# A change to a kernel

A Trainium2 kernel in raw Bass. Each change is traced through the code before it is run; then its result is given, and at the end why.

## The kernel

This version passes the check below. Parts that the changes do not touch are left out, as marked.

~~~python
import concourse.bass as bass
from concourse import mybir
from contextlib import ExitStack
import math
def gps_layer_kernel(nc, x, src, dst, W1, b1, W2, b2, W_qk, b_qk, W_v, b_v, gamma, beta, attention_mask, wr, br,
                     w1, fb1, w2, fb2, out):
    f32, bf16, i32, i16 = mybir.dt.float32, mybir.dt.bfloat16, mybir.dt.int32, mybir.dt.int16
    ALU, ACT, AX = mybir.AluOpType, mybir.ActivationFunctionType, mybir.AxisListType
    ds = bass.ds
    P = 128
    N, D = x.shape
    F = W1.shape[1]
    HID = w1.shape[1]
    E = src.shape[0]
    TILES = math.ceil(N / P)
    LAST = N - (TILES - 1) * P
    KD, KH = D // P, HID // P
    HALF = 8
    PAIR = 2 * HALF
    PAIRS = 4 * math.ceil(math.ceil(E / (PAIR * P)) / 4)
# ... lines 21 to 42 left out
    with ctx:
# ... lines 44 to 49 left out
        xs = sb("xs", [P, TILES, D])
# ... lines 51 to 57 left out
        rstd = sb("rstd", [P, TILES])
        nmr = sb("nmr", [P, TILES])
# ... lines 60 to 74 left out
        sm = sb("sm", [P, 64])
# ... lines 76 to 78 left out
        def carve(*dims, dt=f32, start=None):
            if start is not None:
                at[0] = start
            n = math.prod(dims)
            words = n if dt != bf16 else n // 2
            v = arena[:, at[0]:at[0] + words]
            at[0] += words
            assert at[0] <= ARENA, at[0]
            if dt != f32:
                v = v.bitcast(dt)
            names = " ".join("abcd"[:len(dims)])
            sizes = {"abcd"[i]: dims[i] for i in range(len(dims))}
            return v if len(dims) == 1 else v.rearrange(f"p ({names}) -> p {names}", **sizes)
        oh_r = carve(OH_BUFS, UNIT * PAIR, SUB, dt=bf16, start=0)
        oh_q = carve(OH_BUFS, UNIT * PAIR, SUBS * WIN, dt=bf16)
        wide_r = carve(2, HALF, SUB, dt=bf16, start=0)
        wide_q = carve(2, HALF, SUBS * TILES, dt=bf16)
        r_of = carve(CHUNKS)
        q_of = carve(CHUNKS)
        q_rel = carve(CHUNKS)
        xnA = carve(XN_BUFS, D)
        xTA = carve(2, D)
        zeros_b = carve(SUBS * (TILES + WIN), dt=bf16)
        cols_row = carve(PAIRS // UNIT)[0:1, :].bitcast(i32)
        ones_row = carve(P)[0:1, :]
        statsA = carve(GROUP, 6)
        mean2, ssq, dif = carve(GROUP), carve(GROUP), carve(GROUP)
        iota_n = carve(P)
        assert at[0] <= ARENA - PAIRS - SUBS * TILES
        ring = carve(2 * PAIR, F, start=0)
        S = carve(2, HALF, P)
        after_S = at[0]
        Wk = carve(KD, D)
# ... lines 112 to 118 stand in the diff
        Gs = carve(KD, D)
        GT = carve(KD, D)
        lam = carve(KD, D)
        bvrow = carve(D)
        bqb = carve(KD, P)
        fw1 = carve(KD, HID, start=after_S)
        fw2 = carve(KH, D)
        xnD = gW1[:, :, :].rearrange("p k f -> p (k f)")
        x1 = carve(D)
        ln = carve(D)
        base = carve(D)
        aggs = carve(F)
        H = carve(KH, P)
        T3 = H[:, KH - 3:KH, :]
        ones_m = carve(P, start=0)
        lower = carve(P)
        gt = carve(TILES)
        eq = carve(TILES)
        colsum = carve(TILES)
        BITS = 3
        CAND = (1 << BITS) - 1
        ROUNDS = [(b, min(BITS, 31 - b)) for b in range(0, 31, BITS)][::-1]
        part = carve(CAND)
        cand = carve(CAND)
        steps_of = carve(len(ROUNDS), CAND)
        reach = carve(CAND, TILES)
        ws = carve(TILES)
        before = carve(TILES)
        selw = carve(TILES)
        zer = carve(TILES)
        selection_end = at[0]
        accf = acc[:, 0:TILES, :].rearrange("p t f -> p (t f)")
        src_rows_i = accf[:, 0:ROW].bitcast(i32)
        src_rows = accf[:, ROW:2 * ROW]
        dst_rows_i = accf[:, 2 * ROW:3 * ROW].bitcast(i32)
        dst_rows = accf[:, 3 * ROW:4 * ROW]
        HG = GROUP // 2
        STEPS = TILES // HG
        acc_slots = TILES * F // (HG * D)
        arena_slots = (ARENA - selection_end) // (HG * D)
        SLOTS = acc_slots + arena_slots
        in_acc = accf.rearrange("p (s j d) -> p s j d", s=acc_slots, j=HG)
# ... lines 161 to 166 stand in the diff
        steps32 = carve(SUBS * TILES, start=ARENA - PAIRS - SUBS * TILES)
        stats = sb("stats", [P, 6])
        stats2 = sb("stats2", [P, 2, 6])
        mv = sb("mv", [P, 2])
        bank = [ctx.enter_context(nc.psum_tensor(f"bank{i}", [P, 512], f32)) for i in range(8)]
        visit_sum = [bank[0], bank[1]]
        pT, pK, pE, pG = bank[2], bank[3], bank[4], bank[5]
        pY1, pY = bank[3], bank[4]
        pH = [bank[5], bank[6]]
        pDeg = bank[7]
        ramp2 = bank[7][:, 0:2 * P]
        s_tail_zero = sem("x_tail_zeroed")
        s_xtail = sem("x_tail_loaded")
        s_x = [sem(f"x_group_loaded{g}") for g in range(GROUPS)]
        s_pad = sem("edge_padding_set")
        s_dst = sem("dst_rows_loaded")
        s_src = sem("src_rows_loaded")
        s_w1 = sem("W1_loaded")
        s_small = sem("small_inputs_loaded")
        s_const = sem("constants_made")
# ... lines 187 to 228 left out
        s_mxn = sem("mix_xn_ready")
# ... lines 230 to 233 left out
        s_mb = sem("mix_bias_ready")
        s_mE = sem("mix_exps_ready")
        s_mET = sem("mix_exps_transposed")
        s_mEe = sem("mix_exps_evacuated")
        s_mG = sem("mix_sums_ready")
        s_mu = sem("mix_sums_added")
        s_mch2 = sem("mix_sum_chain")
# ... lines 241 to 279 left out
        def control_words(engine_type, g, first, n):
            _, words = nc.values_load_multi_w_load_instructions(
                ctl[0:1, ds(g, 1), first:first + n].rearrange("p a c -> p (a c)"), engines=[engine_type], min_val=0,
# ... lines 283 to 292 left out
        def extra_steps(eng, engine_type, g, word):
            begin = nc.values_load(ctl[0:1, ds(g, 1), 3:4].rearrange("p a c -> p (a c)"), engines=[engine_type],
# ... lines 295 to 299 left out
        def _(sp):
# ... lines 301 to 309 left out
            def load_x(g):
                tiles = slice(g * GROUP, min((g + 1) * GROUP, TILES - 1))
                sp.dma_start(xs[:, tiles, :], x_tiles[:, tiles, :]).then_inc(s_x[g], 16)
# ... lines 313 to 318 left out
            sp.dma_start(xs[0:LAST, TILES - 1, :], x[(TILES - 1) * P:N, :]).then_inc(s_xtail, 16)
# ... lines 320 to 331 left out
            with sp.Fori(0, GROUPS) as g:
                sp.wait_ge(s_scaled, g + 1)
                sp.dma_start(table_t[0][:, ds(g * GROUP, GROUP), :], acc[:, ds(g * GROUP, GROUP), :]).then_inc(s_tab1, 16)
            with sp.Fori(0, TILES) as t:
                sp.wait_ge(s_fin, t + 1)
                sp.dma_start(table_t[1][:, ds(t, 1), :], acc[:, ds(t, 1), :]).then_inc(s_tab2, 16)
# ... lines 338 to 340 left out
            sp.sem_inc(s_basew, 16)
            with sp.Fori(0, TILES) as t:
                sp.wait_ge(s_base, t + 1)
                sp.dma_start(base_t[:, ds(t, 1), :], base.rearrange("p (a d) -> p a d", a=1)).then_inc(s_basew, 16)
# ... lines 345 to 352 left out
            for j in range(STEPS):
# ... lines 354 to 357 left out
                else:
                    sp.dma_start(out_t[:, j * HG:TILES - 1, :], slots[j % SLOTS][:, 0:HG - 1, :])\
                      .then_inc(s_to[j % SLOTS], 16)
                    sp.dma_start(out[(TILES - 1) * P:N, :], slots[j % SLOTS][0:LAST, HG - 1, :])\
# ... lines 362 to 368 left out
        def _(pool):
            pool.memset(dst_rows_i[0:PAIRS, EDGES_IN_LAST:ROW], PAD_NODE).then_inc(s_pad, 1)
            pool.memset(src_rows_i[0:PAIRS, EDGES_IN_LAST:ROW], 0).then_inc(s_pad, 1)
            pool.memset(xs[:, TILES - 1, :], 0.0).then_inc(s_tail_zero, 1)
# ... lines 373 to 387 left out
            def xn_of_group(g, first):
                pool.wait_ge(s_rstd, g + 1)
                for j in range(0, GROUP, 2):
                    n = g * GROUP + j
                    if not (first and j < XN_BUFS):
                        pool.wait_ge(s_TA, n - (1 if j < 2 else XN_BUFS - 1))
                    pool.tensor_tensor(xnA[:, j % XN_BUFS, :], xs[:, ds(n, 1), :].rearrange("p a d -> p (a d)"),
                                       bc(rstd[:, ds(n, 1)], [P, D]), ALU.mult).then_inc(s_xrA, 1)
                    pool.wait_ge(s_xrA, g * (GROUP // 2) + (j // 2 + 1))
                    pool.tensor_tensor(xnA[:, j % XN_BUFS, :], xnA[:, j % XN_BUFS, :], bc(nmr[:, ds(n, 1)], [P, D]),
                                       ALU.add).then_inc(s_xnA[0], 1)
            xn_of_group(0, True)
            with pool.Fori(1, GROUPS) as g:
                xn_of_group(g, False)
            sets = PAIRS // SETS
            def next_indices(gg):
                pool.tensor_copy(idx_now[:, gg % 2, :], src_idx[:, gg * SETS * PAIR:(gg + 1) * SETS * PAIR])\
                    .then_inc(s_idx, 1)
            def gather_layer(layer):
                for gg in range(sets):
                    pool.wait_ge(s_idx, layer * sets + gg + 1)
                    for i in range(SETS):
                        for h in range(2):
                            pool.wait_ge(s_sum[layer][h], gg * SETS + i + 1)
                            quarter = 2 * (i % 2) + h
                            for k in range(HALF):
                                c = i * PAIR + h * HALF + k
                                pool.indirect_dma_start(
                                    ring[:, quarter * HALF + k, :], None, table[layer],
                                    bass.IndirectOffsetOnAxis(ap=idx_now[:, gg % 2, c:c + 1], axis=0),
                                ).then_inc(s_gath[quarter][k // 2], 16)
                        if i == 1 and gg + 1 < sets:
                            next_indices(gg + 1)
# ... lines 421 to 428 left out
        def _(act):
# ... lines 430 to 437 left out
            def tile_a(g, j, first):
                n = g * GROUP + j
                if not (first and j < XN_BUFS):
                    act.wait_ge(s_TA, n - (1 if j < 2 else XN_BUFS - 1))
                act.activation(xnA[:, j % XN_BUFS, :], xs[:, ds(n, 1), :].rearrange("p a d -> p (a d)"), ACT.Identity,
                               bias=nmr[:, ds(n, 1)], scale=rstd[:, ds(n, 1)]).then_inc(s_xnA[1], 1)
            def tile_b(g, j, first):
                n = g * GROUP + j
                act.wait_ge(s_TA, n + 1)
                if not (first and j < 2):
                    act.wait_ge(s_hA, n - 1)
                act.activation(xTA[:, j % 2, :], bank[2 + j % 2][:, 0:D], ACT.Copy).then_inc(s_TAe, 1)
            def tile_c(g, j):
                n = g * GROUP + j
                act.wait_ge(s_hA, n + 1)
                act.activation(acc[:, ds(n, 1), :].rearrange("p a d -> p (a d)"), bank[4 + j % 2][:, 0:F],
                               ACT.Copy).then_inc(s_hAe, 1)
            def deviations(g):
                act.wait_ge(s_mvA, g + 1)
                act.activation(rstd[:, ds(g * GROUP, GROUP)], ssq, ACT.Sqrt, bias=epscol[:, 0:1],
                               scale=1.0 / D).then_inc(s_sdA, 1)
            def group(g, first, last):
                act.wait_ge(s_rstd, g + 1)
                for j in range(GROUP + 1):
                    if j < GROUP and j % 2 == 0:
                        tile_a(g, j + 1, first)
                    if j < GROUP:
                        tile_b(g, j, first)
                    if j >= 1:
                        tile_c(g, j - 1)
                    if j == GROUP // 3 and not last:
                        deviations(g + 1)
            deviations(0)
            group(0, True, False)
            with act.Fori(1, DEG_GROUPS) as g:
                group(g, False, False)
            act.wait_ge(s_deg, 1)
            for j in range(SUBS):
                last = act.activation(dinv[j * SUB:(j + 1) * SUB, :], pDeg[0:SUB, j:SUBS * TILES:SUBS], ACT.Sqrt, bias=1.0)
            last.then_inc(s_sq, 1)
            with act.Fori(DEG_GROUPS, GROUPS - 1) as g:
                group(g, False, False)
            group(GROUPS - 1, False, True)
            act.wait_ge(s_small, 16 * 11)
            act.wait_ge(s_tab1, 16 * GROUPS)
            act.dma_start(Wk, W_qk[1].rearrange("(k p) e -> p k e", p=P)).then_inc(s_mz, 16)
# ... lines 484 to 506 stand in the diff
            act.wait_ge(s_m3, 2)
            act.activation(sm[:, 34:36], sm[:, 32:34], ACT.Sqrt, bias=epscol[:, 0:1]).then_inc(s_m2, 1)
            act.wait_ge(s_m1, 4)
            act.activation(Pmix[:, :, :].rearrange("p k d -> p (k d)"), pG[:, :], ACT.Copy).then_inc(s_m2, 1)
            act.wait_ge(s_mixed, 1)
            with act.Fori(0, TILES) as t:
                act.activation(xnD, xs[:, ds(t, 1), :].rearrange("p a d -> p (a d)"), ACT.Identity,
                               bias=nmr[:, ds(t, 1)], scale=rstd[:, ds(t, 1)]).then_inc(s_dxn, 1)
                act.wait_ge(s_dT, t + 1)
                act.activation(T3.rearrange("p k n -> p (k n)"), pT[:, 0:3 * P], ACT.Copy).then_inc(s_dTe, 1)
                act.wait_ge(s_var, t + 1)
                act.activation(sm[:, 40:41], mv[:, 1:2], ACT.Sqrt, bias=epscol[:, 0:1]).then_inc(s_sd, 1)
                act.wait_ge(s_lT, t + 1)
                act.activation(T3[:, 0:KD, :].rearrange("p k n -> p (k n)"), pT[:, 0:D], ACT.Copy).then_inc(s_lTe, 1)
                for half in range(2):
                    act.wait_ge(s_h, t * 2 + (half + 1))
                    for k in range(half * (KH // 2), (half + 1) * (KH // 2)):
                        last = act.activation(H[:, k, :], pH[half][:, (k % 4) * P:(k % 4 + 1) * P],
                                              ACT.Gelu_apprx_tanh, bias=fb1col[:, k:k + 1])
                    last.then_inc(s_H, 1)
        @block.tensor
        def _(pe):
# ... lines 529 to 552 left out
            def transposes_a(g, j, first):
                n = g * GROUP + j
                pe.wait_ge(s_xnA[j % 2], g * (GROUP // 2) + (j // 2 + 1))
                if not (first and j < 2):
# ... lines 557 to 561 left out
            def h1_a(g, j, first):
                n = g * GROUP + j
                pe.wait_ge(s_TAe, n + 1)
                if not (first and j < 2):
# ... lines 566 to 570 left out
            def first_columns(g):
                _, words = nc.values_load_multi_w_load_instructions(
                    cols_row[0:1, ds(g * UNITS, UNITS)], engines=[mybir.EngineType.PE], min_val=0,
                    max_val=(1 << 31) - 1)
                cols = []
                for w in words:
                    w = pe.snap(w)
                    for col in (w & 0xFFFF, w >> 16):
                        cols.append(pe.snap(nc.s_assert_within(
                            pe.snap(col), 0, SUBS * (TILES - 1),
                            skip_runtime_bounds_check_because="the kernel's own table of columns holds no other")))
                return cols
            def degrees_of_unit(g, i, cols):
                pe.wait_ge(s_oh, g * UNITS + (i + 1))
                windows_of = [pDeg[0:SUB, ds(cols[i * UNIT + k], SUBS * WIN)] for k in range(UNIT)]
# ... lines 586 to 589 left out
            def group(g, first, windows):
                for j in range(GROUP + 1):
                    if j < GROUP:
                        transposes_a(g, j, first)
                    if windows and j == 0:
                        cols = first_columns(g)
                    if j >= 1:
                        h1_a(g, j - 1, first)
                    if windows and j > GROUP - UNITS:
                        degrees_of_unit(g, j - 1 - (GROUP - UNITS), cols)
            def degrees_in_full(gg, first, last_gg):
                for par in range(2):
                    pe.wait_ge(s_oh, gg * 2 + par + 1)
                    for c in range(HALF):
                        last = nc.tensor.matmul(pDeg[0:SUB, 0:SUBS * TILES], wide_r[:, par, c, :], wide_q[:, par, c, :],
                                                start=(first and par == 0 and c == 0),
                                                stop=(last_gg and par == 1 and c == HALF - 1))
# ... lines 607 to 609 left out
            with pe.If(span < WIN):
                nc.tensor.matmul(pDeg[0:SUB, 0:SUBS * (TILES + WIN)], zeros_b[:, 0:SUB], zeros_b, start=True, stop=False)
                group(0, True, True)
                with pe.Fori(1, DEG_GROUPS) as g:
# ... lines 614 to 616 left out
            with pe.Else():
                group(0, True, False)
                with pe.Fori(1, DEG_GROUPS) as g:
                    group(g, False, False)
                degrees_in_full(0, True, False)
                with pe.Fori(1, PAIRS - 1) as gg:
                    degrees_in_full(gg, False, False)
                degrees_in_full(PAIRS - 1, False, True)
                pe.wait_ge(s_ohu, 2 * PAIRS)
                pe.sem_inc(s_deg, 1)
            with pe.Fori(DEG_GROUPS, GROUPS) as g:
                group(g, False, False)
            def sum_half(h, quarter, gg1, before):
                for k in range(HALF):
                    if k in before:
                        before[k]()
                    if k % 2 == 0:
                        pe.wait_ge(s_gath[quarter][k // 2], gg1)
                    last = nc.tensor.matmul(visit_sum[h][:, 0:F], S[:, h, k, :], ring[:, quarter * HALF + k, :],
                                            start=(k == 0), stop=(k == HALF - 1))
                return last
            def visit(layer, gg1, g1, quarter, before):
                h = quarter % 2
                pe.wait_ge(s_S[layer][h], g1)
                sum_half(h, quarter, gg1, before).then_inc(s_sum[layer][h], 1)
            def extra_visits(layer, gg1, g, par, word):
                with pe.If(word > 0):
                    for h, (begin, windows) in enumerate(extra_steps(pe, mybir.EngineType.PE, g, word)):
                        with pe.Fori(0, windows) as i:
                            pe.wait_ge(s_xS[layer], begin + i + 1)
# ... lines 647 to 653 stand in the diff
                last.then_inc(s_mT, 1)
            def mix_keys(t, e):
                if e == 0:
                    pe.wait_ge(s_mTe, t + 1)
                for k in range(KD):
                    last = nc.tensor.matmul(pK[:, e * P:(e + 1) * P], Wk[:, k, e * P:(e + 1) * P], xT[:, k, :],
                                            start=(k == 0), stop=(k == KD - 1))
                if e == KD - 1:
                    last.then_inc(s_mK, 1)
            def mix_2(t):
                pe.wait_ge(s_mE, t + 1)
# ... lines 665 to 696 stand in the diff
                    last = nc.tensor.transpose(pT[:, k * D + c * P:k * D + (c + 1) * P], Gs[:, c, k * P:(k + 1) * P],
                                               ident[:, :])
            last.then_inc(s_m1, 1)
            for c in range(KD):
                for k in range(KD):
                    last = nc.tensor.transpose(pK[:, c * D + k * P:c * D + (k + 1) * P], Wq[:, k, c * P:(c + 1) * P],
                                               ident[:, :])
            last.then_inc(s_m1, 1)
            pe.wait_ge(s_m2, 1)
            for c in range(KD):
                for k in range(KD):
# ... lines 708 to 715 stand in the diff
                    last = nc.tensor.matmul(pG[:, k * D:(k + 1) * D], WqT[:, c, k * P:(k + 1) * P], lam[:, c, :],
                                            start=(c == 0), stop=(c == KD - 1))
            last.then_inc(s_m1, 1)
            for c in range(KD):
                last = nc.tensor.matmul(pT[:, 0:D], bqb[:, c, :], lam[:, c, :], start=(c == 0), stop=(c == KD - 1))
# ... lines 721 to 727 stand in the diff
                pe.wait_ge(s_dxn, t + 1)
                pe.wait_ge(s_aggs, t + 1)
                nc.tensor.transpose(pT[:, 0:P], aggs, ident[:, :])
                for k in range(KD):
                    last = nc.tensor.transpose(pT[:, (k + 1) * P:(k + 2) * P], xnD[:, k * P:(k + 1) * P], ident[:, :])
                last.then_inc(s_dT, 1)
            def ff_mixed(t):
                pe.wait_ge(s_dTe, t + 1)
                nc.tensor.matmul(pY1[:, 0:D], T3[:, 0, :], gW2[:, :], start=True, stop=False)
                for k in range(KD):
                    last = nc.tensor.matmul(pY1[:, 0:D], T3[:, k + 1, :], Pmix[:, k, :], start=False,
                                            stop=(k == KD - 1))
                last.then_inc(s_y1, 1)
            def ff_2(t):
                pe.wait_ge(s_ln, t + 1)
                for k in range(KD):
                    last = nc.tensor.transpose(pT[:, k * P:(k + 1) * P], ln[:, k * P:(k + 1) * P], ident[:, :])
                last.then_inc(s_lT, 1)
            def ff_hidden(t, half):
                if half == 0:
# ... lines 748 to 761 left out
            with pe.Fori(0, PAIRS // 2) as gg:
                for par in range(2):
                    g = gg * 2 + par
                    gg1 = pe.snap(gg * 32 + (32 + 32 * (PAIRS // 2)))
                    g1 = pe.snap(g + 1)
                    flags, extra = control_words(mybir.EngineType.PE, g, 1, 2)
                    (t0, f0), (t1, f1) = (stage(pe, flags, k) for k in range(2))
                    extra_visits(1, gg1, g, par, extra)
# ... lines 770 to 772 left out
                    visit(1, gg1, g1, 2 * par,
                          {1: lambda: of_tile(f1, ff_3, t1, 0), 4: lambda: of_tile(f1, ff_3, t1, 1),
                           6: lambda: of_tile(f0, ff_1, t0)})
                    visit(1, gg1, g1, 2 * par + 1,
# ... lines 777 to 784 left out
            with pe.Fori(tend, TILES) as t:
# ... lines 786 to 800 left out
        def _(dve):
# ... lines 802 to 815 left out
            def stats_of_group(g):
# ... lines 817 to 819 left out
                for j in range(GROUP):
                    last = dve.bn_stats(statsA[:, j, :],
                                        xs[:, ds(g * GROUP + j, 1), :].rearrange("p a d -> p (a d)"))
# ... lines 823 to 829 left out
                dve.scalar_tensor_tensor(dif, dif, float(D) / 4, dif, ALU.mult, ALU.mult)\
# ... lines 831 to 833 left out
            def scales_of_group(g):
                dve.wait_ge(s_sdA, g + 1)
                gs = ds(g * GROUP, GROUP)
                dve.reciprocal(rstd[:, gs], rstd[:, gs]).then_inc(s_rcpA, 1)
                dve.wait_ge(s_rcpA, g + 1)
                dve.scalar_tensor_tensor(nmr[:, gs], mean2, -0.5, rstd[:, gs],
                                         ALU.mult, ALU.mult).then_inc(s_rstd, 1)
# ... lines 841 to 865 left out
            link(dve.tensor_scalar(low_row, m_r, float(SUBS), None, ALU.mult))
            dve.sem_inc(s_zero, 1)
            low2 = low_row.rearrange("p (u k) -> p u k", k=UNIT)
            dve.scalar_tensor_tensor(cols_row, low2[:, :, 1], 65536.0, low2[:, :, 0], ALU.mult, ALU.add)
# ... lines 870 to 872 left out
            dve.sem_inc(s_win, 1)
# ... lines 874 to 888 left out
            def one_hots(kinds, cols, chunks):
                for to, of, width in kinds:
                    last = dve.tensor_tensor(
                        to, bc(steps32[:, 0:width].rearrange("p (a n) -> p a n", a=1), [P, chunks, width]),
                        bc(of[:, cols].rearrange("p (c a) -> p c a", a=1), [P, chunks, width]), ALU.is_equal)
                last.then_inc(s_oh, 1)
            def unit(g, i, first):
                if not (first and i < OH_BUFS):
                    dve.wait_ge(s_ohu, g * UNITS + (i if i == 0 else i - 3))
                one_hots(((oh_r[:, i % OH_BUFS], r_of, SUB), (oh_q[:, i % OH_BUFS], q_rel, SUBS * WIN)),
                         ds((g * UNITS + i) * (UNIT * PAIR), UNIT * PAIR), UNIT * PAIR)
            def in_full(gg, first):
                for par in range(2):
                    if not first:
                        dve.wait_ge(s_ohu, gg * 2 + par - 1)
                    one_hots(((wide_r[:, par], r_of, SUB), (wide_q[:, par], q_of, SUBS * TILES)),
                             ds(gg * PAIR + par * HALF, HALF), HALF)
            def group(g, first):
                for i in range(UNITS):
                    if i == (2 if first else 0):
                        stats_of_group(g + 1)
                    unit(g, i, first)
                    if i == UNITS - 3:
                        scales_of_group(g + 1)
            def control_table():
# ... lines 914 to 932 left out
                link(dve.scalar_tensor_tensor(tmp_r, flag_r, 128.0, rel_r, ALU.mult, ALU.add))
                link(dve.scalar_tensor_tensor(done_w, tmp_r[:, 0:PAIRS + 1], 256.0, tmp_r[:, 1:PAIRS + 2], ALU.mult,
# ... lines 935 to 947 left out
                link(dve.scalar_tensor_tensor(both_r, cnt2[:, :, 1], 256.0, cnt2[:, :, 0], ALU.mult, ALU.add))
                link(dve.tensor_tensor(both_r, both_r, some_r, ALU.mult))
                link(dve.tensor_copy(words(2, PAIRS), both_r))
                link(dve.tensor_tensor(steps_r, cnt2[:, :, 0], cnt2[:, :, 1], ALU.add))
                link(dve.scalar_tensor_tensor(steps_r, steps_r, 2.0, some_r, ALU.add, ALU.mult))
# ... lines 953 to 962 left out
            with dve.Else():
# ... lines 964 to 969 left out
                with dve.Fori(1, PAIRS) as gg:
                    in_full(gg, False)
            def scale(g):
                gs = slice(g * GROUP, (g + 1) * GROUP)
                dve.wait_ge(s_hAe, (g + 1) * GROUP)
                dve.tensor_tensor(acc[:, gs, :], acc[:, gs, :],
                                  bc(dinv[:, gs].rearrange("p (t a) -> p t a", a=1), [P, GROUP, F]),
                                  ALU.mult).then_inc(s_scaled, 1)
# ... lines 978 to 985 left out
            for g in range(DEG_GROUPS + 1, GROUPS):
                if g > DEG_GROUPS + 1:
                    stats_of_group(g)
                scale(scaled)
                scaled += 1
                scales_of_group(g)
            for g in range(scaled, GROUPS):
                scale(g)
# ... lines 994 to 996 left out
            link(dve.memset(Gs, 0.0))
            dve.wait_ge(s_small, 16 * 11)
            dve.wait_ge(s_tab1, 16 * GROUPS)
            for layer in range(2):
                for h in range(2):
                    dve.sem_inc(s_sum[layer][h], 2)
            def build(g, h, turn, base):
                return dve.scalar_tensor_tensor(
                    S[:, h], bc(dst_of[:, ds(g * PAIR + h * HALF, HALF)].rearrange("p (c a) -> p c a", a=1), [P, HALF, P]),
                    base, bc(ramp2[:, ds(turn, P)].rearrange("p (a n) -> p a n", a=1), [P, HALF, P]),
                    ALU.subtract, ALU.is_equal)
            def build_main(layer, g, h, turn):
                build(g, h, turn, base_col[:, ds(g * 2 + h, 1)]).then_inc(s_S[layer][h], 1)
            def add(h, t, turn):
                for k, mask in enumerate((from_base, below_base)):
                    a = acc[:, ds(t + k, 1), :].rearrange("p a f -> p (a f)")
                    last = dve.scalar_tensor_tensor(a, visit_sum[h][:, 0:F], mask[:, ds(turn, 1)], a, ALU.mult, ALU.add)
# ... lines 1014 to 1017 left out
            def extra_visits(layer, g, at_places, word):
                with dve.If(word > 0):
                    for h, (begin, windows) in enumerate(extra_steps(dve, mybir.EngineType.DVE, g, word)):
                        tile, turn = at_places[h]
                        base = sm[:, 61:62]
                        dve.tensor_copy(base, base_col[:, ds(g * 2 + h, 1)]).then_inc(s_xb[layer], 1)
                        dve.wait_ge(s_xb[layer], begin + 1)
                        dve.sem_inc(s_passed, 1)
                        with dve.Fori(0, windows) as i:
                            build(g, h, turn, base).then_inc(s_xS[layer], 1)
                            dve.wait_ge(s_xsum[layer], begin + i + 1)
                            here = nc.s_assert_within(
                                tile + i, 0, TILES - 1,
                                skip_runtime_bounds_check_because="a window begins at or below a node of the graph")
                            add(h, here, turn).then_inc(s_xfl[layer], 1)
                            dve.wait_ge(s_xfl[layer], begin + i + 1)
                            dve.tensor_scalar(base, base, float(P), None, ALU.add).then_inc(s_xb[layer], 1)
                            dve.wait_ge(s_xb[layer], begin + i + 2)
                            dve.sem_inc(s_passed, 1)
                        dve.memset(S[:, h], 0.0).then_inc(s_xS[layer], 1)
                        dve.sem_inc(s_xfl[layer], 1)
            def first_builds(layer):
                now, = control_words(mybir.EngineType.DVE, 0, 0, 1)
                for h, (_, turn) in enumerate(places(dve, now)):
                    build_main(layer, 0, h, turn)
            def finish_layer_1(t):
                a = acc[:, ds(t, 1), :].rearrange("p a f -> p (a f)")
                di = dinv[:, ds(t, 1)]
                dve.scalar_tensor_tensor(a, a, di, b1row[:, :], ALU.mult, ALU.add).then_inc(s_fin0, 1)
                dve.wait_ge(s_fin0, t + 1)
                dve.tensor_scalar(a, a, 0.0, di, ALU.max, ALU.mult).then_inc(s_fin, 1)
            def mix_1(t, n):
                k = [0]
                def step(ins):
                    k[0] += 1
# ... lines 1053 to 1058 stand in the diff
                step(dve.tensor_tensor(sm[:, 30:32], sm[:, 28:30], sm[:, 16:18], ALU.max))
                dve.tensor_tensor(sm[:, 20:22], sm[:, 16:18], sm[:, 30:32], ALU.subtract)
# ... lines 1061 to 1077 stand in the diff
                t0, f0 = stage(dve, flags, 0)
# ... lines 1079 to 1086 stand in the diff
                if n is not None:
                    mix_1(g, n)
                dve.wait_ge(s_fl[0][0], g1)
                add_main(0, 1, at_places[1], g3)
# ... lines 1091 to 1105 stand in the diff
                last = dve.tensor_scalar(Gs[:, c, :], Gs[:, c, :], sm[:, 18 + c:19 + c], None, ALU.mult)
            last.then_inc(s_m3, 1)
            dve.tensor_copy(bqb, bc(sm[:, 12:14].rearrange("p (k a) -> p k a", a=1), [P, KD, P]))
            dve.wait_ge(s_m1, 3)
            link(dve.tensor_tensor(lam, pE[:, :].rearrange("p (c d) -> p c d", c=KD),
                                   bc(bvrow.rearrange("p (a d) -> p a d", a=1), [P, KD, D]), ALU.add))
            for c in range(KD):
                link(dve.bn_stats(stats2[:, c, :], lam[:, c, :]))
                link(dve.bn_aggr(mv[:, :], stats2[:, c, :]))
# ... lines 1115 to 1122 stand in the diff
            link(dve.tensor_tensor(sm[:, 36:38], sm[:, 36:38], sm[:, 34:36], ALU.mult))
            link(dve.tensor_tensor(sm[:, 36:38], sm[:, 10:12], sm[:, 36:38], ALU.subtract))
            for c in range(KD):
# ... lines 1126 to 1139 stand in the diff
            first_builds(1)
            with dve.Fori(tend, TILES) as t:
                finish_layer_1(t)
            dve.wait_ge(s_tab2, 16 * TILES)
            class Chain:
                PER = 7
                def __init__(self, k=0):
                    self.k = k
                def step(self, t, ins):
                    self.k += 1
                    assert self.k <= Chain.PER
                    ins.then_inc(s_dch, 1)
                    dve.wait_ge(s_dch, t * Chain.PER + self.k)
            def ff_1(t, ch):
                ch.step(t, dve.tensor_scalar(aggs, acc[:, ds(t, 1), :].rearrange("p a f -> p (a f)"), dinv[:, ds(t, 1)],
                                             None, ALU.mult))
                dve.sem_inc(s_aggs, 1)
                ch.step(t, dve.tensor_tensor(x1, xs[:, ds(t, 1), :].rearrange("p a f -> p (a f)"), crow[:, :],
                                             ALU.add))
                dve.sem_inc(s_passed, 1)
            def ff_norm(t, ch):
# ... lines 1161 to 1163 left out
                dve.sem_inc(s_passed, 1)
# ... lines 1165 to 1167 left out
                dve.tensor_scalar(ln, x1, mv[:, 0:1], sm[:, 41:42], ALU.subtract, ALU.mult).then_inc(s_ln, 1)
            def ff_route(t, ch):
# ... lines 1170 to 1173 left out
                ch.step(t, dve.tensor_tensor_reduce(out=x1, in0=ln, in1=wrrow[:, :], scale=1.0, scalar=0.0,
                                                    op0=ALU.mult, op1=ALU.add, accum_out=sm[:, 42:43]))
                ch.step(t, dve.tensor_tensor(sm[:, 43:44], sm[:, 42:43], brcol[:, :], ALU.add))
                dve.tensor_copy(wts[:, ds(t, 1)], sm[:, 43:44])
                assert ch.k == Chain.PER
            def ff_3(t):
                rows = xs[:, ds(t, 1), :].rearrange("p a f -> p (a f)")
# ... lines 1181 to 1183 left out
                dve.tensor_scalar(rows, rows, sm[:, 43:44], None, ALU.mult).then_inc(s_wd, 1)
# ... lines 1185 to 1187 left out
            def pair_of_layer_2(g, last=False):
                g1, g3 = (g + 1, g + 3) if isinstance(g, int) else (dve.snap(g + 1), dve.snap(g + 3))
# ... lines 1190 to 1199 left out
                if not last:
                    build_main(1, g1, 0, turns[0])
# ... lines 1202 to 1205 left out
                dve.wait_ge(s_fl[1][0], g1)
                add_main(1, 1, at_places[1], g3)
                if not last:
                    dve.wait_ge(s_fl[1][1], g1)
                    build_main(1, g1, 1, turns[1])
            pair_of_layer_2(0)
            with dve.Fori(1, PAIRS - 1) as g:
# ... lines 1213 to 1219 left out
            def prepare_selection():
# ... lines 1221 to 1228 left out
                link(dve.tensor_scalar(sm[:, 57:58], lower[:, LAST:LAST + 1], 1.0, 3.0e38, ALU.subtract, ALU.mult))
            def leftover(t, before):
                ch = Chain()
                ff_1(t, ch)
                if before is not None:
                    ff_3(before)
                ff_norm(t, ch)
                ff_route(t, ch)
                if before is None:
                    prepare_selection()
            leftover(tend, None)
            with dve.If(tend + 1 < TILES):
                with dve.Fori(tend + 1, TILES) as t:
# ... lines 1242 to 1246 left out
            link(dve.tensor_tensor(wts[:, TILES - 1:TILES], wts[:, TILES - 1:TILES], lower[:, LAST:LAST + 1], ALU.mult))
            link(dve.tensor_tensor(wts[:, TILES - 1:TILES], wts[:, TILES - 1:TILES], sm[:, 57:58], ALU.add))
            link(dve.memset(key_i, 0))
            link(dve.tensor_scalar(eq, wts[:, :], 0.0, 0.0, ALU.is_ge, ALU.add, accum_out=part[:, 0:1]))
            dve.sem_inc(s_part, 1)
            dve.wait_ge(s_cnt, 1)
            link(dve.tensor_scalar(sm[:, 55:56], bank[2][:, 0:1], float(KSEL), None, ALU.is_ge))
            link(dve.tensor_scalar(sm[:, 58:59], sm[:, 55:56], 2.0, -1.0, ALU.mult, ALU.add))
            link(dve.tensor_scalar(sm[:, 56:57], sm[:, 55:56], float(KSEL - (N - KSEL + 1)), float(N - KSEL + 1),
                                   ALU.mult, ALU.add))
            link(dve.tensor_scalar(ws, wts[:, :], sm[:, 58:59], None, ALU.mult))
            link(dve.tensor_tensor(ws[:, TILES - 1:TILES], ws[:, TILES - 1:TILES], lower[:, LAST:LAST + 1], ALU.mult))
            link(dve.tensor_tensor(ws[:, TILES - 1:TILES], ws[:, TILES - 1:TILES], sm[:, 57:58], ALU.add))
            for i, (b, n) in enumerate(ROUNDS):
# ... lines 1261 to 1263 left out
                for c in range(m):
                    last = dve.tensor_scalar(reach[:, c, :], ws, cand[:, c:c + 1], 0.0, ALU.is_ge, ALU.add,
                                             accum_out=part[:, c:c + 1])
                last.then_inc(s_part, 1)
                dve.wait_ge(s_cnt, i + 2)
                link(dve.tensor_scalar(cand[:, 0:m], bank[2][:, 0:m], sm[:, 56:57], 0.0, ALU.is_ge, ALU.add,
                                       accum_out=rb))
                link(dve.tensor_scalar(add_i, rb, float(1 << b), None, ALU.mult))
                link(dve.tensor_tensor(key_i, key_i, add_i, ALU.bitwise_or))
            link(dve.tensor_scalar(key, key, sm[:, 58:59], None, ALU.mult))
            thr = key
            link(dve.tensor_scalar(gt, wts[:, :], thr, 0.0, ALU.is_gt, ALU.add, accum_out=sm[:, 51:52]))
            link(dve.memset(colsum, 0.0))
            link(dve.tensor_scalar(eq, wts[:, :], thr, None, ALU.is_equal))
            dve.sem_inc(s_part, 1)
            dve.wait_ge(s_cnt, 2 + len(ROUNDS))
            link(dve.tensor_copy(colsum, bank[2][:, 0:TILES]))
            link(dve.tensor_tensor_scan(before, colsum, zer, 0.0, ALU.add, ALU.add))
            link(dve.tensor_tensor(before, before, colsum, ALU.subtract))
            link(dve.tensor_tensor(before, before, bank[3][:, 0:TILES], ALU.add))
            link(dve.tensor_scalar(sm[:, 59:60], bank[4][:, 0:1], -1.0, float(KSEL), ALU.mult, ALU.add))
            link(dve.scalar_tensor_tensor(selw, before, sm[:, 59:60], eq, ALU.is_lt, ALU.mult))
            link(dve.tensor_tensor(selw, selw, gt, ALU.add))
            for i in range(STEPS):
                dve.wait_ge(s_tl[i % SLOTS], 16 * (i // SLOTS + 1))
                for j in range(HG):
                    t = i * HG + j
                    last = dve.scalar_tensor_tensor(slots[i % SLOTS][:, j, :], xs[:, t, :], selw[:, t:t + 1],
                                                    slots[i % SLOTS][:, j, :], ALU.mult, ALU.add)
# ... lines 1293 to 1315 left out
~~~

## The check

Each version is built for the chip and then run in the instruction-level simulator with its race detector on. The run must end, and the outputs must be finite and agree with the reference within bounds. A version can fail by a data race, a semaphore race, a deadlock, NaN or inf, wrong values, a read of memory that it has not written, or a refusal by the build. The simulator fills memory that was never written with NaN and refuses most reads of bytes that still belong to an earlier tile.

## Change 1, to the kernel above

~~~diff
--- before.py
+++ after.py
@@ -112,7 +112,7 @@
         Wv = carve(KD, D)
         Wq = carve(KD, D)
         WqT = carve(KD, D)
-        xn = carve(D)
+        xn2 = carve(2, D)
         xT = carve(KD, P)
         ET = carve(KD, P)
         En = carve(KD, P)
@@ -161,6 +161,8 @@
         in_arena = arena[:, ARENA - arena_slots * HG * D:ARENA].rearrange("p (s j d) -> p s j d", s=arena_slots, j=HG)
         slots = [in_acc[:, i] for i in range(acc_slots)] + [in_arena[:, i] for i in range(arena_slots)]
         rng = sm[:, 0:4]
+        factors = [sm[:, 22:24], sm[:, 44:46]]
+        totals = [sm[:, 26:28], sm[:, 46:48]]
         rrow = accf[0:1, 4 * ROW:4 * ROW + 26 * PAIRS].rearrange("p (r n) -> p r n", r=13)
         low_row = rrow[:, 5, PAIRS:2 * PAIRS]
         low_of = carve(PAIRS, start=ARENA - PAIRS)
@@ -484,23 +486,23 @@
             act.dma_start(Wq, W_qk[0].rearrange("(k p) e -> p k e", p=P)).then_inc(s_mz, 16)
             act.dma_start(Wv, W_v.rearrange("(k p) e -> p k e", p=P)).then_inc(s_mz, 16)
             act.dma_start(bvrow, row(b_v)).then_inc(s_mz, 16)
-            def mix(t, n):
-                act.wait_ge(s_mG, t + 1)
-                act.activation(xn, xs[:, ds(t, 1), :].rearrange("p a d -> p (a d)"), ACT.Identity,
-                               bias=nmr[:, ds(t, 1)], scale=rstd[:, ds(t, 1)]).then_inc(s_mxn, 1)
+            def mix(t, of, n):
+                factor, total = factors[of], totals[of]
                 act.wait_ge(s_mT, t + 1)
                 act.activation(xT.rearrange("p k n -> p (k n)"), pT[:, 0:D], ACT.Copy).then_inc(s_mTe, 1)
                 act.wait_ge(s_mb, t + 1)
-                act.activation(sm[:, 22:24], sm[:, 20:22], ACT.Exp)
+                act.activation(factor, sm[:, 20:22], ACT.Exp)
                 for k in range(KD):
                     last = act.activation(ET[:, k, 0:n], pK[:, k * P:k * P + n], ACT.Exp, bias=sm[:, 24 + k:25 + k],
-                                          accum_out=sm[:, 26 + k:27 + k])
+                                          accum_out=total[:, k:k + 1])
                 last.then_inc(s_mE, 1)
                 act.wait_ge(s_mET, t + 1)
                 act.activation(En.rearrange("p k n -> p (k n)"), pE[:, 0:D], ACT.Copy).then_inc(s_mEe, 1)
-            with act.Fori(0, TILES - 1) as t:
-                mix(t, P)
-            mix(TILES - 1, LAST)
+            with act.Fori(0, TILES // 2 - 1) as m:
+                for of in range(2):
+                    mix(m * 2 + of, of, P)
+            mix(TILES - 2, 0, P)
+            mix(TILES - 1, 1, LAST)
             for i, (dsts, srcs) in enumerate(((GT, pT), (WqT, pK))):
                 act.wait_ge(s_m1, i + 1)
                 act.activation(dsts.rearrange("p k d -> p (k d)"), srcs[:, :], ACT.Copy).then_inc(s_m2, 1)
@@ -647,7 +649,7 @@
                             sum_half(h, 2 * par + h, gg1, {}).then_inc(s_xsum[layer], 1)
                         pe.wait_ge(s_xS[layer], begin + windows + 1)
                         pe.sem_inc(s_xsum[layer], 1)
-            def mix_1(t):
+            def mix_1(t, xn):
                 pe.wait_ge(s_mxn, t + 1)
                 for k in range(KD):
                     last = nc.tensor.transpose(pT[:, k * P:(k + 1) * P], xn[:, k * P:(k + 1) * P], ident[:, :])
@@ -665,32 +667,38 @@
                 for k in range(KD):
                     last = nc.tensor.transpose(pE[:, k * P:(k + 1) * P], ET[:, k, :], ident[:, :])
                 last.then_inc(s_mET, 1)
-            def mix_3(t):
+            def mix_3(t, xn, first):
                 pe.wait_ge(s_mEe, t + 1)
+                if not first:
+                    pe.wait_ge(s_mu, t)
                 for k in range(KD):
                     last = nc.tensor.matmul(pG[:, k * D:(k + 1) * D], En[:, k, :], xn, start=True, stop=True)
                 last.then_inc(s_mG, 1)
             pe.wait_ge(s_ctl, 1)
             pe.wait_ge(s_small, 16 * 11)
             pe.wait_ge(s_mz, 16 * 4)
-            pe.sem_inc(s_mG, 1)
-            def pair_of_layer_1(gg, par, mixing):
+            def pair_of_layer_1(gg, par, begins, ends, first=False):
                 g = gg * 2 + par
                 gg1 = pe.snap(gg * 32 + 32)
                 g1 = pe.snap(g + 1)
                 _, extra = control_words(mybir.EngineType.PE, g, 1, 2)
                 extra_visits(0, gg1, g, par, extra)
-                if mixing:
-                    visit(0, gg1, g1, 2 * par,
-                          {0: lambda: mix_1(g), 4: lambda: mix_keys(g, 0), 6: lambda: mix_keys(g, 1)})
-                    visit(0, gg1, g1, 2 * par + 1, {6: lambda: mix_2(g)})
-                    mix_3(g)
-                else:
-                    visit(0, gg1, g1, 2 * par, {})
-                    visit(0, gg1, g1, 2 * par + 1, {})
-            with pe.Fori(0, TILES // 2) as gg:
+                first_half, second_half = {}, {}
+                if ends:
+                    first_half[2] = lambda: mix_2(g - 1)
+                    second_half[6] = lambda: mix_3(g - 1, xn2[:, 1 - par, :], first)
+                if begins:
+                    first_half[4] = lambda: mix_1(g, xn2[:, par, :])
+                    second_half[0] = lambda: mix_keys(g, 0)
+                    second_half[2] = lambda: mix_keys(g, 1)
+                visit(0, gg1, g1, 2 * par, first_half)
+                visit(0, gg1, g1, 2 * par + 1, second_half)
+            pair_of_layer_1(0, 0, True, False)
+            pair_of_layer_1(0, 1, True, True, first=True)
+            with pe.Fori(1, TILES // 2) as gg:
                 for par in range(2):
-                    pair_of_layer_1(gg, par, True)
+                    pair_of_layer_1(gg, par, True, True)
+            pair_of_layer_1(TILES // 2, 0, False, True)
             pe.wait_ge(s_m3, 1)
             for c in range(KD):
                 for k in range(KD):
@@ -708,8 +716,7 @@
                     last = nc.tensor.matmul(pE[:, c * D:(c + 1) * D], GT[:, k, c * P:(c + 1) * P], Wv[:, k, :],
                                             start=(k == 0), stop=(k == KD - 1))
             last.then_inc(s_m1, 1)
-            for par in range(2):
-                pair_of_layer_1(TILES // 2, par, False)
+            pair_of_layer_1(TILES // 2, 1, False, False)
             pe.wait_ge(s_m3, 3)
             for k in range(KD):
                 for c in range(KD):
@@ -721,7 +728,7 @@
             last.then_inc(s_m1, 1)
             with pe.Fori(TILES // 2 + 1, PAIRS // 2) as gg:
                 for par in range(2):
-                    pair_of_layer_1(gg, par, False)
+                    pair_of_layer_1(gg, par, False, False)
             pe.wait_ge(s_mixed, 1)
             pe.wait_ge(s_fw, 32)
             def ff_1(t):
@@ -1053,6 +1060,8 @@
                     ins.then_inc(s_mch, 1)
                     dve.wait_ge(s_mch, t * 5 + k[0])
                 dve.wait_ge(s_mK, t + 1)
+                if n < P:
+                    dve.memset(ET[:, :, n:P], 0.0)
                 step(dve.tensor_reduce(sm[:, 28:30], pK[:, 0:D].rearrange("p (k n) -> p k n", k=KD)[:, :, 0:n], AX.X,
                                        ALU.max))
                 step(dve.tensor_tensor(sm[:, 28:30], sm[:, 28:30], sm[:, 14:16], ALU.add))
@@ -1061,17 +1070,20 @@
                 step(dve.tensor_tensor(sm[:, 24:26], sm[:, 14:16], sm[:, 30:32], ALU.subtract))
                 step(dve.tensor_copy(sm[:, 16:18], sm[:, 30:32]))
                 dve.sem_inc(s_mb, 1)
-            def mix_3(t):
+            def mix_3(t, of):
                 dve.wait_ge(s_mE, t + 1)
-                dve.tensor_tensor(sm[:, 18:20], sm[:, 18:20], sm[:, 22:24], ALU.mult).then_inc(s_mch2, 1)
+                dve.tensor_tensor(sm[:, 18:20], sm[:, 18:20], factors[of], ALU.mult).then_inc(s_mch2, 1)
                 dve.wait_ge(s_mch2, t + 1)
-                dve.tensor_tensor(sm[:, 18:20], sm[:, 18:20], sm[:, 26:28], ALU.add)
-                dve.wait_ge(s_mG, t + 2)
+                dve.tensor_tensor(sm[:, 18:20], sm[:, 18:20], totals[of], ALU.add)
+                dve.wait_ge(s_mG, t + 1)
                 for k in range(KD):
-                    last = dve.scalar_tensor_tensor(Gs[:, k, :], Gs[:, k, :], sm[:, 22 + k:23 + k],
+                    last = dve.scalar_tensor_tensor(Gs[:, k, :], Gs[:, k, :], factors[of][:, k:k + 1],
                                                     pG[:, k * D:(k + 1) * D], ALU.mult, ALU.add)
                 last.then_inc(s_mu, 1)
-            def pair_of_layer_1(g, n, before, last=False):
+            def mix_xn(t, of):
+                dve.tensor_scalar(xn2[:, of, :], xs[:, ds(t, 1), :].rearrange("p a d -> p (a d)"), rstd[:, ds(t, 1)],
+                                  nmr[:, ds(t, 1)], ALU.mult, ALU.add).then_inc(s_mxn, 1)
+            def pair_of_layer_1(g, par, n=None, before=False, after=False, last=False):
                 g1, g3 = (g + 1, g + 3) if isinstance(g, int) else (dve.snap(g + 1), dve.snap(g + 3))
                 now, flags, extra = control_words(mybir.EngineType.DVE, g, 0, 3)
                 at_places, turns = places(dve, now), next_turns(dve, flags)
@@ -1079,8 +1091,6 @@
                 extra_visits(0, g, at_places, extra)
                 with dve.If(f0 > 0):
                     finish_layer_1(t0)
-                if before is not None:
-                    mix_3(before)
                 add_main(0, 0, at_places[0], g3)
                 if not last:
                     build_main(0, g1, 0, turns[0])
@@ -1091,15 +1101,18 @@
                 if not last:
                     dve.wait_ge(s_fl[0][1], g1)
                     build_main(0, g1, 1, turns[1])
+                if before:
+                    mix_3(g - 1, 1 - par)
+                if after:
+                    mix_xn(g + 1, 1 - par)
             first_builds(0)
-            pair_of_layer_1(0, P, None)
-            with dve.Fori(1, TILES - 1) as g:
-                pair_of_layer_1(g, P, g - 1)
-            mix_3(TILES - 2)
-            dve.memset(ET[:, :, LAST:P], 0.0)
-            with dve.Fori(TILES - 1, TILES) as g:
-                pair_of_layer_1(g, LAST, None)
-            mix_3(TILES - 1)
+            mix_xn(0, 0)
+            pair_of_layer_1(0, 0, n=P, after=True)
+            with dve.Fori(0, TILES // 2 - 1) as m:
+                for par in (1, 0):
+                    pair_of_layer_1(m * 2 + (2 - par), par, n=P, before=True, after=True)
+            pair_of_layer_1(TILES - 1, 1, n=LAST, before=True)
+            pair_of_layer_1(TILES, 0, before=True)
             dve.wait_ge(s_mu, TILES)
             link(dve.reciprocal(sm[:, 18:20], sm[:, 18:20]))
             for c in range(KD):
@@ -1115,8 +1128,7 @@
                 dve.tensor_copy(sm[:, 36 + c:37 + c], mv[:, 0:1])
                 link(dve.tensor_copy(sm[:, 32 + c:33 + c], mv[:, 1:2]))
             dve.sem_inc(s_m3, 1)
-            with dve.Fori(TILES, TILES + 1) as g:
-                pair_of_layer_1(g, None, None)
+            pair_of_layer_1(TILES + 1, 1)
             dve.wait_ge(s_m2, 3)
             link(dve.reciprocal(sm[:, 34:36], sm[:, 34:36]))
             link(dve.tensor_tensor(sm[:, 34:36], sm[:, 34:36], sm[:, 8:10], ALU.mult))
@@ -1126,14 +1138,12 @@
                 last = dve.tensor_scalar(lam[:, c, :], lam[:, c, :], sm[:, 34 + c:35 + c], sm[:, 36 + c:37 + c],
                                          ALU.mult, ALU.add)
             last.then_inc(s_m3, 1)
-            with dve.Fori(TILES + 1, TILES + 2) as g:
-                pair_of_layer_1(g, None, None)
             dve.wait_ge(s_m1, 5)
             dve.wait_ge(s_m2, 4)
             dve.tensor_tensor(crow[:, :], crow[:, :], pT[:, 0:D], ALU.add).then_inc(s_mixed, 1)
             with dve.Fori(TILES + 2, PAIRS - 1) as g:
-                pair_of_layer_1(g, None, None)
-            pair_of_layer_1(PAIRS - 1, None, None, last=True)
+                pair_of_layer_1(g, 0)
+            pair_of_layer_1(PAIRS - 1, 1, last=True)
             flags, = control_words(mybir.EngineType.DVE, PAIRS, 1, 1)
             tend, _ = stage(dve, flags, 0)
             dve.wait_ge(s_fl[0][1], PAIRS)
~~~

### Trace

1. The hunks in order.
 - `xn` becomes `xn2 = carve(2, D)`; the names behind it shift by D words.
 - `factors` and `totals` alternate over `sm` 22:24 / 44:46 and 26:28 / 46:48.
 - ACT `mix` loses its `s_mG` wait and its write of `xn`, and runs by twos.
 - PE `mix_1` and `mix_3` take an `xn`; `mix_3` gains a wait on `s_mu`; the initial `s_mG` increment goes; a pair now begins tile g and ends tile g-1.
 - PE runs pair TILES before the weight transposes and pair TILES+1 after the pE matmuls.
 - DVE `mix_1` takes the ET memset; `mix_3` moves to the end of the pair; `mix_xn` is new and increments `s_mxn`; the pair loops are re-cut.

2. Space. `Wk` to `bqb` grow by D words. With KD = D // P, the mix region follows `after_S`, as does the region `fw1`, `fw2`, `x1`, `ln`, `base`, `aggs`, `H`. `carve` asserts against `ARENA`. The growth is one row of D floats, and every user goes through the names. HID and ARENA are not printed, so no full total can be formed.

3. Does the shift put `Gs` on live bytes, since `link(dve.memset(Gs, 0.0))` stands before the wait on `s_tab1`? By then every `scale(g)` has waited `s_hAe` up to `(g + 1) * GROUP`. So all PE `h1_a` products were made and all of ACT's evacuations done, and with them the reads of `xnA` and `xTA`. The degree work precedes `dinv`, which the scales use. The phase A carves are dead there.

4. Who writes `xn2` before its first read? `mix_xn(0, 0)` follows the `s_tab1` wait and increments `s_mxn` to 1; PE `mix_1(0)` waits for 1. Its inputs `rstd` and `nmr` are DVE's own writes, but ACT's `group` waited on their `s_rstd` and DVE waited on ACT's `s_hAe` afterwards. A `tensor_scalar` with two fp32 [P,1] operands is legal on this engine. Pair 0 ends with `mix_xn(1, 1)`, and `mix_1(1, xn2[:, 1, :])` waits for 2.

5. Can `mix_xn` overwrite a slot that PE still reads? At the end of pair g DVE runs `mix_3(g - 1, 1 - par)`, which waits `s_mG` >= g, then `mix_xn(g + 1, 1 - par)`. PE's `mix_3(g-1, xn2[:, 1 - par, :])` carries that increment on its last matmul. For g = 1: slot 0 is read for tile 0, `s_mG` reaches 1, slot 0 is refilled for tile 2. For g = TILES-2 (par 0), slot 1 receives tile TILES-1. The refill is ordered.

6. Does `mix_1(t)` on DVE now overwrite `sm` 20:22 and 24:26 before ACT's Exp of tile t-1 has read them, since `mix_3(t-1)` with its `s_mE` wait comes later? `mix_1(t)` waits `s_mK` >= t+1. PE issues `mix_keys(t)` in the second half of pair t, behind `mix_2(t-1)` in the first half, which waits `s_mE` >= t. The chain through PE orders the reads.

7. ACT lost its `s_mG` wait. What does that leave for `En`, `xT`, `ET` and the factors?
 - `En` of tile t is written after `s_mET` >= t+1. The transposes behind that count are issued after PE's `mix_3(t-1)`. The Trainium skill states that MATMULs start and complete in program order, so the reads of the old `En` are over.
 - `xT` of tile t is written after `s_mT` >= t+1, from transposes behind `mix_keys(t-1)`.
 - `ET` of tile t is written after ACT itself waited `s_mET` >= t.
 - `factors[of]` and `totals[of]` of tile t are written after `s_mb` >= t+1. DVE gives it in pair t, after `mix_3(t-2)` at the end of pair t-1. With t = 2, slot 0 was consumed at the end of pair 1.

8. PSUM banks.
 - pT: `mix_1(t)` follows `mix_keys(t-1)`, which waited `s_mTe` >= t.
 - pK: `mix_keys(t)` follows `mix_2(t-1)`, so ACT's Exps are done, and DVE's maximum preceded `s_mb`.
 - pE: `mix_2(t)` follows `mix_3(t-1)`, which waited `s_mEe` >= t.
 - pG: `mix_3(t)` waits `s_mu` >= t, DVE's last read for tile t-1; tile 0 has no earlier tile to wait for. The visits sum into banks 0 and 1, so a `start=True` elsewhere clears none of their bits.

9. Counts. `s_mG` now starts at 0; DVE waits t+1, PE gives one per tile. `s_mch` still takes five steps per tile, as the ET memset is not a step. On DVE, m = 0 gives g = 1 and 2, the last m gives TILES-3 and TILES-2, then TILES-1 and TILES follow. PE runs (0,0), (0,1), gg = 1 to TILES//2 - 1, then (TILES//2, 0). ACT covers 0 to TILES-3, then two singles. All agree for even TILES, which the former PE loop over `TILES // 2` already required.

10. Deadlock, pair g. PE's first half needs `s_mE` >= g, from `s_mb` in DVE pair g-1, and `s_mxn` >= g+1, from the end of that pair. ACT then waits `s_mET` >= g, given at once by `mix_2(g-1)`, and goes on to tile g, giving the `s_mTe` that `mix_keys` needs. `s_S[0][1]` for pair g was built in DVE pair g-1. PE's `mix_3(g-1)` needs `s_mu` >= g-1, also from DVE pair g-1. So PE's pair g needs nothing from DVE's pair g beyond its extra visits, whose code is not changed. No cycle forms.

11. The tail. DVE's memset of ET[LAST:P] comes after `s_mK` >= TILES, behind PE's `mix_2(TILES-2)`. ACT writes only 0:LAST, and PE's transposes wait `s_mE`, behind `s_mb`. So the columns are zero and nothing races. After pair TILES DVE waits `s_mu` >= TILES, then raises `s_m3` to 1. PE does the transposes and pE, giving `s_m1` = 3, then pair TILES+1. DVE waits for 3, raises `s_m3` to 2, runs pair TILES+1 and then gives the third. PE's wait for 3 stands after that pair. The orders match.

12. Same-engine chains. DVE's add into `sm` 18:20 precedes the next tile's multiply by a whole pair. In that pair DVE waits `s_fl[0][0]` for its own later work, so that pair is not back to back. `Gs` is re-read only after `s_mG` >= t+1, which PE gives after `s_mu` >= t.

13. `sm` 44:48 are new columns, written by ACT before DVE reads them; the printed later users, 32:38, 40:44 and 51 upward among them, do not name them. Lines left out could name them, but ff code runs after `s_mixed`. Nested expressions such as `t * 5 + k[0]` with t = 2m+1 are affine, like printed ones.

14. Forecast: no fault survives. The riskiest new access is the refill of `xn2` by `mix_xn`, closed by `dve.wait_ge(s_mG, t + 1)` just before it; next comes `En` without `s_mG`, closed by PE's order. A small remainder lies in the left-out lines and in registers for the doubled DVE loop body.

Verdict before the run: it passes the check (chance of passing: 82 in 100).

### Result

The version passed the check. It also gave the right result on a Trainium2 chip.

## Why change 1 passed

A near version failed with a data race:

~~~text
RaceCondition: Single-core race (core 0)
READ(sm) without proper synchronization with prior op WRITE(sm) which is Activation instruction #276, but this READ is only synchronized with Activation instructions through #275.
Prior Instruction I-11734 : ACT Activation wait:S[mix_bias_ready]>=R[Activation_tmp_11729] out=[dt.float32@sm_set+22:[[64, 128], [1, 2]]] in=[dt.float32@sm_set+20:[[64, 128], [1, 2]], 0, 1, 0] func=ActivationFunctionType.Exp 
[cut]
~~~

From that version to this one:

~~~diff
--- before.py
+++ after.py
@@ -162,4 +162,6 @@
         slots = [in_acc[:, i] for i in range(acc_slots)] + [in_arena[:, i] for i in range(arena_slots)]
         rng = sm[:, 0:4]
+        factors = [sm[:, 22:24], sm[:, 44:46]]
+        totals = [sm[:, 26:28], sm[:, 46:48]]
         rrow = accf[0:1, 4 * ROW:4 * ROW + 26 * PAIRS].rearrange("p (r n) -> p r n", r=13)
         low_row = rrow[:, 5, PAIRS:2 * PAIRS]
@@ -485,18 +487,21 @@
             act.dma_start(Wv, W_v.rearrange("(k p) e -> p k e", p=P)).then_inc(s_mz, 16)
             act.dma_start(bvrow, row(b_v)).then_inc(s_mz, 16)
-            def mix(t, n):
+            def mix(t, of, n):
+                factor, total = factors[of], totals[of]
                 act.wait_ge(s_mT, t + 1)
                 act.activation(xT.rearrange("p k n -> p (k n)"), pT[:, 0:D], ACT.Copy).then_inc(s_mTe, 1)
                 act.wait_ge(s_mb, t + 1)
-                act.activation(sm[:, 22:24], sm[:, 20:22], ACT.Exp)
+                act.activation(factor, sm[:, 20:22], ACT.Exp)
                 for k in range(KD):
                     last = act.activation(ET[:, k, 0:n], pK[:, k * P:k * P + n], ACT.Exp, bias=sm[:, 24 + k:25 + k],
-                                          accum_out=sm[:, 26 + k:27 + k])
+                                          accum_out=total[:, k:k + 1])
                 last.then_inc(s_mE, 1)
                 act.wait_ge(s_mET, t + 1)
                 act.activation(En.rearrange("p k n -> p (k n)"), pE[:, 0:D], ACT.Copy).then_inc(s_mEe, 1)
-            with act.Fori(0, TILES - 1) as t:
-                mix(t, P)
-            mix(TILES - 1, LAST)
+            with act.Fori(0, TILES // 2 - 1) as m:
+                for of in range(2):
+                    mix(m * 2 + of, of, P)
+            mix(TILES - 2, 0, P)
+            mix(TILES - 1, 1, LAST)
             for i, (dsts, srcs) in enumerate(((GT, pT), (WqT, pK))):
                 act.wait_ge(s_m1, i + 1)
@@ -1066,12 +1071,12 @@
                 step(dve.tensor_copy(sm[:, 16:18], sm[:, 30:32]))
                 dve.sem_inc(s_mb, 1)
-            def mix_3(t):
+            def mix_3(t, of):
                 dve.wait_ge(s_mE, t + 1)
-                dve.tensor_tensor(sm[:, 18:20], sm[:, 18:20], sm[:, 22:24], ALU.mult).then_inc(s_mch2, 1)
+                dve.tensor_tensor(sm[:, 18:20], sm[:, 18:20], factors[of], ALU.mult).then_inc(s_mch2, 1)
                 dve.wait_ge(s_mch2, t + 1)
-                dve.tensor_tensor(sm[:, 18:20], sm[:, 18:20], sm[:, 26:28], ALU.add)
+                dve.tensor_tensor(sm[:, 18:20], sm[:, 18:20], totals[of], ALU.add)
                 dve.wait_ge(s_mG, t + 1)
                 for k in range(KD):
-                    last = dve.scalar_tensor_tensor(Gs[:, k, :], Gs[:, k, :], sm[:, 22 + k:23 + k],
+                    last = dve.scalar_tensor_tensor(Gs[:, k, :], Gs[:, k, :], factors[of][:, k:k + 1],
                                                     pG[:, k * D:(k + 1) * D], ALU.mult, ALU.add)
                 last.then_inc(s_mu, 1)
@@ -1098,5 +1103,5 @@
                     build_main(0, g1, 1, turns[1])
                 if before:
-                    mix_3(g - 1)
+                    mix_3(g - 1, 1 - par)
                 if after:
                     mix_xn(g + 1, 1 - par)
~~~

The easiest place to break was the rescale factor. DVE now runs `mix_3(g - 1, 1 - par)` at the end of pair g, after `mix_1` of tile g has done `dve.sem_inc(s_mb, 1)`. That increment lets ACT pass `act.wait_ge(s_mb, t + 1)` and write tile g's factor before tile g-1's factor has been read.

What keeps it right is `factors = [sm[:, 22:24], sm[:, 44:46]]` with `totals` beside it. Tile g writes the other slot. The slot's previous user, tile g-2, was consumed at the end of pair g-1, before pair g's `s_mb` increment.

The near version had one slot: ACT wrote `sm[:, 22:24]` for every tile. Its message names that Exp, `out=[dt.float32@sm_set+22`, waiting on `mix_bias_ready`, as the write. The unordered read is likely `mix_3`'s use of `sm[:, 22:24]`. It was ordered only through #275, likely the xT copy just before the Exp, which DVE reaches through `s_mTe`, `mix_keys` and `s_mK`. DVE's wait `s_mE` >= g covers only tile g-1's Exps. The rule, from the code and the message, is that a lagging consumer needs an ordering against the next producer's write or a second slot.

The trace in hindsight. The forecast was right. Step 7's last bullet decided it: it follows `factors[of]` and `totals[of]` to `s_mb` and recounts that slot 0 of tile 0 was "consumed at the end of pair 1", before tile 2's write. Step 14 names the `xn2` refill as the riskiest access; the near run shows the factor slot broke when left single, though step 7 had closed it. Step 13 rested on left-out lines for `sm` 44:48, step 2 on an unprinted ARENA, and step 12 on `s_fl` increments that are not printed. The pass settles these doubts for the simulator, and the reported chip run gave the right result; register use, a doubt in step 14, also built.

To carry over. When a change makes a consumer run one tile later than before, check for each small per-tile operand whether the increment that releases the next tile's write comes before the delayed read, and if so whether the operand alternates between two slots.
